# First full macaron block kernel (MoE FFN, causal linear attention, MoE FFN) in hand-synchronised Bass

A Trainium2 kernel in raw Bass, reviewed for correctness before it was run.

## The reference

~~~python
import numpy as np
import jax
import jax.numpy as jnp
def _softmax(x, axis=-1):
    return jax.nn.softmax(x, axis=axis)
def _gelu(x):
    return jax.nn.gelu(x, approximate=True)
def _silu(x):
    return jax.nn.silu(x)
def _sigmoid(x):
    return jax.nn.sigmoid(x)
def _layernorm(x, axis=-1, eps=1e-05):
    m = jnp.mean(x, axis=axis, keepdims=True)
    v = jnp.var(x, axis=axis, keepdims=True)
    return (x - m) / jnp.sqrt(v + eps)
def _scatter_add(tgt, idx, src, axis=0):
    return tgt.at[idx].add(src)
def _segment_sum(src, seg, n):
    return jax.ops.segment_sum(src, seg, n)
kernel_name = 'mk_macaron_d1_jaxref_r8_098fc4'
def setup_inputs(seed: int=0):
    np.random.seed(seed)
    _w = jnp.asarray
    def _L0_attn_setup():
        import jax, jax.numpy as jnp
        import numpy as np
        B, T, D = (8, 96, 128)
        H = 16
        DH = D // H
        ROPE_BASE = 10000.0
        def _rope_tables(length, dim, dtype):
            inv_freq = 1.0 / ROPE_BASE ** (jnp.arange(0, dim, 2, dtype=jnp.float32) / dim)
            ang = jnp.arange(length, dtype=jnp.float32)[:, None] * inv_freq[None, :]
            cos = jnp.concatenate([jnp.cos(ang), jnp.cos(ang)], axis=-1).astype(dtype)
            sin = jnp.concatenate([jnp.sin(ang), jnp.sin(ang)], axis=-1).astype(dtype)
            return (cos, sin)
        def _rotate_half(x):
            half = x.shape[-1] // 2
            return jnp.concatenate([-x[..., half:], x[..., :half]], axis=-1)
        def _apply_rope(x, cos, sin):
            return x * cos[None, None] + _rotate_half(x) * sin[None, None]
        key = jax.random.key(seed)
        kx, kw, kb = jax.random.split(key, 3)
        x = jax.random.normal(kx, (B, T, D), dtype=jnp.float32)
        bound = 1.0 / np.sqrt(D)
        W_qkv = jax.random.uniform(kw, (3 * D, D), dtype=jnp.float32, minval=-bound, maxval=bound)
        b_qkv = jax.random.uniform(kb, (3 * D,), dtype=jnp.float32, minval=-bound, maxval=bound)
        return {'x': x, 'W_qkv': W_qkv, 'b_qkv': b_qkv}
    _L0_attn_in = _L0_attn_setup()
    def _L0_ffn_setup():
        import jax, jax.numpy as jnp
        import numpy as np
        B, S, D = (2, 256, 128)
        E, G, K = (32, 8, 4)
        H, SH = (256, 256)
        CAP_FACTOR = 1.25
        def _l2norm(v):
            n = jnp.linalg.norm(v, axis=-1, keepdims=True)
            return v / jnp.maximum(n, 1e-12)
        key = jax.random.key(seed)
        ks = jax.random.split(key, 10)
        x = jax.random.normal(ks[0], (B, S, D), jnp.float32)
        group_centroids = jax.random.normal(ks[1], (G, D), jnp.float32) * 0.02
        expert_centroids = jax.random.normal(ks[2], (E, D), jnp.float32) * 0.02
        bias = jnp.zeros((E,), jnp.float32)
        sd_in = 1.0 / np.sqrt(D).astype(np.float32)
        sd_h = 1.0 / np.sqrt(H).astype(np.float32)
        wg = jax.random.normal(ks[3], (E, D, H), jnp.float32) * sd_in
        wu = jax.random.normal(ks[4], (E, D, H), jnp.float32) * sd_in
        wd = jax.random.normal(ks[5], (E, H, D), jnp.float32) * sd_h
        sg = jax.random.normal(ks[6], (D, SH), jnp.float32) * sd_in
        su = jax.random.normal(ks[7], (D, SH), jnp.float32) * sd_in
        sd_w = jax.random.normal(ks[8], (SH, D), jnp.float32) * sd_h
        return dict(x=x, group_centroids=group_centroids, expert_centroids=expert_centroids, bias=bias, wg=wg, wu=wu, wd=wd, sg=sg, su=su, sd=sd_w)
    _L0_ffn_in = _L0_ffn_setup()
    _d = {'L0_attn_x': _L0_attn_in['x'], 'L0_attn_W_qkv': _L0_attn_in['W_qkv'], 'L0_attn_b_qkv': _L0_attn_in['b_qkv'], 'L0_ffn_group_centroids': _L0_ffn_in['group_centroids'], 'L0_ffn_expert_centroids': _L0_ffn_in['expert_centroids'], 'L0_ffn_bias': _L0_ffn_in['bias'], 'L0_ffn_wg': _L0_ffn_in['wg'], 'L0_ffn_wu': _L0_ffn_in['wu'], 'L0_ffn_wd': _L0_ffn_in['wd'], 'L0_ffn_sg': _L0_ffn_in['sg'], 'L0_ffn_su': _L0_ffn_in['su'], 'L0_ffn_sd': _L0_ffn_in['sd']}
    _x0 = _d['L0_attn_x']
    _d['L0_attn_x'] = jax.random.normal(jax.random.fold_in(jax.random.key(seed), 1), (1, 2048, 128), dtype=_x0.dtype)
    del _x0
    return _d
def reference(L0_attn_x, L0_attn_W_qkv, L0_attn_b_qkv, L0_ffn_group_centroids, L0_ffn_expert_centroids, L0_ffn_bias, L0_ffn_wg, L0_ffn_wu, L0_ffn_wd, L0_ffn_sg, L0_ffn_su, L0_ffn_sd):
    def _L0_attn_ref(x, W_qkv, b_qkv):
        import jax, jax.numpy as jnp
        import numpy as np
        B, T, D = (8, 96, 128)
        H = 16
        DH = D // H
        ROPE_BASE = 10000.0
        def _rope_tables(length, dim, dtype):
            inv_freq = 1.0 / ROPE_BASE ** (jnp.arange(0, dim, 2, dtype=jnp.float32) / dim)
            ang = jnp.arange(length, dtype=jnp.float32)[:, None] * inv_freq[None, :]
            cos = jnp.concatenate([jnp.cos(ang), jnp.cos(ang)], axis=-1).astype(dtype)
            sin = jnp.concatenate([jnp.sin(ang), jnp.sin(ang)], axis=-1).astype(dtype)
            return (cos, sin)
        def _rotate_half(x):
            half = x.shape[-1] // 2
            return jnp.concatenate([-x[..., half:], x[..., :half]], axis=-1)
        def _apply_rope(x, cos, sin):
            return x * cos[None, None] + _rotate_half(x) * sin[None, None]
        batch, length, dim = x.shape
        qkv = x @ W_qkv.T + b_qkv
        q, k, v = jnp.split(qkv, 3, axis=-1)
        def to_heads(t):
            return t.reshape(batch, length, H, DH).transpose(0, 2, 1, 3)
        q, k, v = (to_heads(q), to_heads(k), to_heads(v))
        cos, sin = _rope_tables(length, DH, x.dtype)
        q = _apply_rope(q, cos, sin)
        k = _apply_rope(k, cos, sin)
        scores = jnp.einsum('bhtd,bhsd->bhts', q, k)
        mask = jnp.tril(jnp.ones((length, length), dtype=x.dtype))
        retention = scores * mask[None, None]
        out = jnp.einsum('bhts,bhsd->bhtd', retention, v)
        return out.transpose(0, 2, 1, 3).reshape(batch, length, dim)
    def _L0_ffn_ref(x, group_centroids, expert_centroids, bias, wg, wu, wd, sg, su, sd):
        import jax, jax.numpy as jnp
        import numpy as np
        B, S, D = (2, 256, 128)
        E, G, K = (32, 8, 4)
        H, SH = (256, 256)
        CAP_FACTOR = 1.25
        def _l2norm(v):
            n = jnp.linalg.norm(v, axis=-1, keepdims=True)
            return v / jnp.maximum(n, 1e-12)
        b, s, d = x.shape
        xf = x.reshape(-1, d)
        N = xf.shape[0]
        shared = jax.nn.silu(xf @ sg) * (xf @ su) @ sd
        xn = _l2norm(xf)
        group_scores = xn @ _l2norm(group_centroids).T
        n_top_groups = max(1, G // 2)
        _, top_group_idx = jax.lax.top_k(group_scores, n_top_groups)
        expert_scores = xn @ _l2norm(expert_centroids).T + bias
        expert_to_group = jnp.arange(E) // (E // G)
        sel = jnp.zeros((N, G), xf.dtype).at[jnp.arange(N)[:, None], top_group_idx].set(1.0)
        group_mask = sel[:, expert_to_group]
        masked = expert_scores * group_mask + (1.0 - group_mask) * -1000000000.0
        top_scores, top_idx = jax.lax.top_k(masked, K)
        gates = jax.nn.softmax(top_scores, axis=-1)
        capacity = max(1, int(N / E * K * CAP_FACTOR))
        flat_e = top_idx.reshape(-1)
        flat_g = gates.reshape(-1)
        tok = jnp.repeat(jnp.arange(N), K)
        onehot = jax.nn.one_hot(flat_e, E, dtype=jnp.int32)
        pos = jnp.cumsum(onehot, axis=0)[jnp.arange(N * K), flat_e] - 1
        keep = pos < capacity
        e_s = jnp.where(keep, flat_e, E)
        p_s = jnp.where(keep, pos, 0)
        buf = jnp.zeros((E + 1, capacity, d), xf.dtype).at[e_s, p_s].set(xf[tok])[:E]
        h = jax.nn.silu(jnp.einsum('ecd,edh->ech', buf, wg)) * jnp.einsum('ecd,edh->ech', buf, wu)
        out_e = jnp.einsum('ech,ehd->ecd', h, wd)
        gathered = out_e[flat_e, jnp.minimum(pos, capacity - 1)]
        contrib = gathered * (flat_g * keep.astype(xf.dtype))[:, None]
        routed = jnp.zeros_like(xf).at[tok].add(contrib)
        return (shared + routed).reshape(b, s, d)
    x = L0_attn_x
    x = x + 0.5 * _L0_ffn_ref(_layernorm(x, axis=-1), L0_ffn_group_centroids, L0_ffn_expert_centroids, L0_ffn_bias, L0_ffn_wg, L0_ffn_wu, L0_ffn_wd, L0_ffn_sg, L0_ffn_su, L0_ffn_sd)
    x = x + _L0_attn_ref(_layernorm(x, axis=-1), L0_attn_W_qkv, L0_attn_b_qkv)
    x = x + 0.5 * _L0_ffn_ref(_layernorm(x, axis=-1), L0_ffn_group_centroids, L0_ffn_expert_centroids, L0_ffn_bias, L0_ffn_wg, L0_ffn_wu, L0_ffn_wd, L0_ffn_sg, L0_ffn_su, L0_ffn_sd)
    return x
_drawn_inputs = setup_inputs
def setup_inputs(seed=0):
    import zlib
    import numpy as np
    out = dict(_drawn_inputs(seed))
    spreads = {'L0_ffn_bias': (0.0, 0.1)}
    factors = {}
    for name, (base, spread) in spreads.items():
        noise = np.random.default_rng([zlib.crc32(name.encode()), seed]).standard_normal(out[name].shape)
        drawn = base * np.exp(spread * noise) if base else spread * noise
        out[name] = jnp.asarray(drawn.astype(out[name].dtype))
    for name, factor in factors.items():
        out[name] = (out[name] * factor).astype(out[name].dtype)
    return out
~~~

## The kernel

A first version; none has passed the check yet.

The kernel keeps the 2048×128 residual in SBUF and runs FFN, attention and FFN over four groups of four token tiles. Each FFN routes tokens by group-limited top-k and scatters rows with gate and destination into per-expert DRAM slots. It then runs 32 experts through a double-buffered pipeline and scatters the scaled results back to one row per token and choice. Attention is causal linear attention in 128-token chunks with a running block-diagonal k·v state. All ordering comes from cumulative semaphores whose wait values are computed from the loop registers.

~~~python
from contextlib import ExitStack
import numpy as np
import concourse.bass as bass
from concourse import mybir
F32 = mybir.dt.float32
U32 = mybir.dt.uint32
ALU = mybir.AluOpType
ACT = mybir.ActivationFunctionType
AX = mybir.AxisListType
P = 128
D = 128
TOKENS = 2048
TILES = TOKENS // P
GT = 4
GROUPS = TILES // GT
GW = GT * P
E = 32
NG = 8
EPG = E // NG
K = 4
H = 256
HC = H // P
CAP = max(1, int(TOKENS / E * K * 1.25))
FULL = CAP // P
REST = CAP - FULL * P
ST = FULL + 1
SLOTS = E * CAP
FAR = 1 << 16
ROW = D + 2
HEADS = 16
DH = D // HEADS
HB = 4
ROPE_BASE = 10000.0
LN_EPS = 1e-5
SIZES = [P] * FULL + [REST]
XB = 4
C_IDENT, C_TRI, C_STRICT, C_ONES, C_BLOCK = (i * P for i in range(5))
C_HEAD = 5 * P
C_IOTA = C_HEAD + HB
C_COS = C_IOTA + E
C_SIN = C_COS + TILES * DH
C_ALL = C_SIN + TILES * DH
def shape_constants():
    c = np.zeros((P, C_ALL), np.float32)
    i = np.arange(P)
    c[:, C_IDENT:C_IDENT + P] = i[:, None] == i[None, :]
    c[:, C_TRI:C_TRI + P] = i[:, None] <= i[None, :]
    c[:, C_STRICT:C_STRICT + P] = i[:, None] < i[None, :]
    c[:, C_ONES:C_ONES + P] = 1.0
    c[:, C_BLOCK:C_BLOCK + P] = i[:, None] // DH == i[None, :] // DH
    c[:, C_HEAD:C_HEAD + HB] = (i[:, None] // DH) % HB == np.arange(HB)[None, :]
    c[:, C_IOTA:C_IOTA + E] = np.arange(E)[None, :]
    freq = np.float32(1) / np.float32(ROPE_BASE) ** (np.arange(0, DH, 2, dtype=np.float32) / np.float32(DH))
    ang = np.arange(TOKENS, dtype=np.float32)[:, None] * freq[None, :]
    cos = np.concatenate([np.cos(ang), np.cos(ang)], 1)
    sin = np.concatenate([-np.sin(ang), np.sin(ang)], 1)
    for at, t in ((C_COS, cos), (C_SIN, sin)):
        c[:, at:at + TILES * DH] = t.reshape(TILES, P, DH).transpose(1, 0, 2).reshape(P, -1)
    place = (np.arange(TILES)[None, :, None] * P + i[:, None, None]) * K + np.arange(K)[None, None, :]
    return c, np.ascontiguousarray(place.reshape(P, TILES * K)).astype(np.uint32)
def macaron(nc, x, consts, places, wqkv, bqkv, cents, ebias, ew, sgu, sd, out):
    x_t = x.rearrange("(t p) d -> p t d", p=P)
    out_t = out.rearrange("(t p) d -> p t d", p=P)
    with ExitStack() as ctx:
        def sb(name, shape, dt=F32):
            return ctx.enter_context(nc.sbuf_tensor(name, shape, dt))
        def sem(name):
            return ctx.enter_context(nc.semaphore(name))
        slots = [nc.dram_tensor(f"slots{f}", [SLOTS, ROW], F32, kind="Internal").ap() for f in range(2)]
        routed = [nc.dram_tensor(f"routed{f}", [TOKENS * K, D], F32, kind="Internal").ap() for f in range(2)]
        bank = [ctx.enter_context(nc.psum_tensor(f"bank{i}", [P, 512], F32)) for i in range(8)]
        cst = sb("cst", [P, C_ALL])
        plc = sb("plc", [P, TILES * K], U32)
        w_qkv = sb("w_qkv", [P, 3 * D])
        b_qkv = sb("b_qkv", [P, 3 * D])
        cen = sb("cen", [NG + E, D])
        cen_sq = sb("cen_sq", [NG + E, D])
        cen_n = sb("cen_n", [NG + E, 4])
        cenT = sb("cenT", [P, NG + E])
        e_bias = sb("e_bias", [P, E])
        w_sgu = sb("w_sgu", [P, 2 * H])
        w_sd = sb("w_sd", [P, HC * D])
        zeros = sb("zeros", [P, 2048])
        empty = sb("empty", [P, 10 * ROW])
        xres = sb("xres", [P, TILES * D])
        st = sb("st", [P, GT, 6])
        mv = sb("mv", [P, GT, 2])
        ve = sb("ve", [P, GT])
        sq = sb("sq", [P, 2, GT])
        rs = sb("rs", [P, 2, GT])
        rn0 = sb("rn0", [P, GT])
        rn = sb("rn", [P, GT])
        xf = sb("xf", [P, GT, D])
        xfT = sb("xfT", [P, GW])
        gs = sb("gs", [P, HC, GW])
        hs = sb("hs", [P, HC, GW])
        sc = sb("sc", [P, GT, NG + E])
        es = sb("es", [P, GT, E])
        g8 = sb("g8", [P, GT, 8])
        gi8 = sb("gi8", [P, GT, 8], U32)
        gif = sb("gif", [P, GT, K])
        geq = sb("geq", [P, GT * K, NG])
        gm = sb("gm", [P, GT, NG])
        pen = sb("pen", [P, GT, NG])
        mk0 = sb("mk0", [P, GT * NG, EPG])
        mk = sb("mk", [P, GT * NG, EPG])
        v8 = sb("v8", [P, GT, 8])
        vi8 = sb("vi8", [P, GT, 8], U32)
        eif = sb("eif", [P, GT, K])
        dlt = sb("dlt", [P, GT, K])
        th = sb("th", [P, GT, K])
        num = sb("num", [P, GT, K])
        den = sb("den", [P, GT, K])
        rden = sb("rden", [P, GT, K])
        ex = sb("ex", [P, GT, K])
        sm = sb("sm", [P, GT])
        rsm = sb("rsm", [P, GT])
        oh = sb("oh", [P, GT * K, E])
        cnt = sb("cnt", [P, GT, E])
        seen = sb("seen", [P, GT + 1, E])
        pe_ = sb("pe_", [P, GT * K, E])
        pos = sb("pos", [P, GT * K])
        far = sb("far", [P, GT * K])
        slot0 = sb("slot0", [P, GT * K])
        slot = sb("slot", [P, GT * K], U32)
        rows = sb("rows", [P, GT, K, ROW])
        w_e = [sb(f"w_e{b}", [P, 3 * H]) for b in range(2)]
        xb = [sb(f"xb{b}", [P, ST, ROW]) for b in range(XB)]
        xbT = [sb(f"xbT{b}", [P, CAP]) for b in range(2)]
        eg = sb("eg", [P, HC, CAP])
        eh = [sb(f"eh{b}", [P, HC, CAP]) for b in range(2)]
        eo = [sb(f"eo{b}", [P, ST, D]) for b in range(2)]
        yk = sb("yk", [P, GT, K * D])
        y2 = sb("y2", [P, GT, 2 * D])
        y1 = sb("y1", [P, GT, D])
        qkv = [sb(f"qkv{b}", [P, 3 * D]) for b in range(2)]
        rc = sb("rc", [P, 2 * HEADS, DH])
        rr = sb("rr", [P, 2 * HEADS, DH])
        qk = [sb(f"qk{b}", [P, 2 * D]) for b in range(2)]
        qkT = [sb(f"qkT{b}", [P, 2 * P]) for b in range(2)]
        qx = sb("qx", [P, HB, P])
        pr = sb("pr", [P, HB, 4 * P])
        kvm = sb("kvm", [P, D])
        state = sb("state", [P, D])
        ident = cst[:, C_IDENT:C_IDENT + P]
        tri = cst[:, C_TRI:C_TRI + P]
        strict = cst[:, C_STRICT:C_STRICT + P]
        ones = cst[:, C_ONES:C_ONES + P]
        block_mask = cst[:, C_BLOCK:C_BLOCK + P]
        head_mask = cst[:, C_HEAD:C_HEAD + HB]
        iota = cst[:, C_IOTA:C_IOTA + E]
        names = """consts_in small_in x_in empty_set empty_sent0 zeros_sent0 slots_sent routed_sent
            empty_sent1 zeros_sent1 cen_in cen_square cen_root cen_inv0 cen_inv cen_scaled cen_turned cenT_ready
            stats mean_var var_eps var_inv sq_ready roots xf_ready xf_turned xfT_ready
            norm_floor norm_inv router_out gates_up shared_gate shared_hidden shared_out base_ready
            scores_n es_ready g_top g_idx g_idxf g_eq g_mask g_pen mk_half mk_ready v_top v_idx v_idxf
            delta tanh_ready e_num e_den e_rden e_exp e_sum e_rsum hot count seen_ready prefix_out
            pos_part pos_ready far_ready slot_half slot_ready rows_x rows_gate
            x_turned xT_ready e_gate_out e_up_out e_gate_act e_hidden e_down e_scaled
            yk_in y_pairs y_sum x1_ready qkv_out qkv_biased rope_parts rope_ready qk_turned qkT_ready
            qx_ready score_out masked attn_out kv_out x2_ready kv_masked state_ready out_sent""".split()
        S = {n: sem(n) for n in names}
        passed = {e: sem(f"passed_{n}") for n, e in (("dve", nc.vector.engine), ("pool", nc.gpsimd.engine))}
        s_w = [sem(f"weights_in{b}") for b in range(2)]
        s_xb = [sem(f"slots_in{b}") for b in range(XB)]
        s_sc = [sem(f"results_sent{b}") for b in range(XB)]
        block = ctx.enter_context(nc.Block())
        def bc(ap, axis, n):
            shape = list(ap.shape)
            shape.insert(axis, n)
            return ap.unsqueeze(axis).to_broadcast(shape)
        def expert(f, i, d):
            return XB * i + (E * f + d)
        def sent_count(f, i, d):
            return (i + (E // XB * f + d // XB + 1)) * (16 * ST)
        def wait_alone(eng, name, value):
            eng.wait_ge(S[name], value)
            eng.sem_inc(passed[eng.engine], 1)
        def xres_of(g):
            return xres[:, bass.ds(g * GW, GW)].rearrange("p (j d) -> p j d", j=GT)
        def ln_pass(f, g, second=True):
            return g if f == 0 else GROUPS + 2 * g + (1 if second else 0)
        @block.vector
        def _(dve):
            def norm(n, g, ready):
                xr = xres_of(g)
                ready()
                for j in range(GT):
                    i = nc.vector.bn_stats(st[:, j, :], xr[:, j, :])
                i.then_inc(S["stats"], 1)
                wait_alone(dve, "stats", n + 1)
                for j in range(GT):
                    i = nc.vector.bn_aggr(mv[:, j, :], st[:, j, :])
                i.then_inc(S["mean_var"], 1)
                dve.wait_ge(S["mean_var"], n + 1)
                nc.vector.tensor_scalar(ve[:], mv[:, :, 1], LN_EPS, None, ALU.add).then_inc(S["var_eps"], 1)
                dve.wait_ge(S["var_eps"], n + 1)
                nc.vector.reciprocal(sq[:, 0, :], ve[:]).then_inc(S["var_inv"], 1)
                dve.wait_ge(S["var_inv"], n + 1)
                nc.vector.scalar_tensor_tensor(out=sq[:, 1, :], in0=mv[:, :, 1], scalar=float(D), in1=sq[:, 0, :],
                                               op0=ALU.mult, op1=ALU.mult).then_inc(S["sq_ready"], 1)
                dve.wait_ge(S["roots"], n + 1)
                for j in range(GT):
                    nc.vector.tensor_scalar(xf[:, j, :], xr[:, j, :], mv[:, j, 0:1], rs[:, 0, j:j + 1],
                                            ALU.subtract, ALU.mult).then_inc(S["xf_ready"], 1)
            def route(q, n, g):
                nc.vector.tensor_scalar(rn0[:], rs[:, 1, :], 1e-12, None, ALU.max).then_inc(S["norm_floor"], 1)
                dve.wait_ge(S["norm_floor"], q + 1)
                nc.vector.reciprocal(rn[:], rn0[:]).then_inc(S["norm_inv"], 1)
                dve.wait_ge(S["norm_inv"], q + 1)
                dve.wait_ge(S["router_out"], q + 1)
                nc.vector.tensor_tensor(sc[:], bank[1][:, 0:GT * (NG + E)].rearrange("p (j e) -> p j e", j=GT),
                                        bc(rn[:], 2, NG + E), ALU.mult).then_inc(S["scores_n"], 1)
                dve.wait_ge(S["scores_n"], q + 1)
                nc.vector.tensor_tensor(es[:], sc[:, :, NG:], bc(e_bias[:], 1, GT), ALU.add).then_inc(S["es_ready"], 1)
                for j in range(GT):
                    i = nc.vector.max(g8[:, j, :], sc[:, j, 0:NG])
                i.then_inc(S["g_top"], 1)
                wait_alone(dve, "g_top", q + 1)
                for j in range(GT):
                    i = nc.vector.max_index(gi8[:, j, :], g8[:, j, :], sc[:, j, 0:NG])
                i.then_inc(S["g_idx"], 1)
                dve.wait_ge(S["g_idx"], q + 1)
                nc.vector.tensor_copy(gif[:], gi8[:, :, 0:K]).then_inc(S["g_idxf"], 1)
                dve.wait_ge(S["g_idxf"], q + 1)
                nc.vector.tensor_tensor(geq[:], bc(gif[:].rearrange("p j k -> p (j k)"), 2, NG),
                                        bc(iota[:, 0:NG], 1, GT * K), ALU.is_equal).then_inc(S["g_eq"], 1)
                dve.wait_ge(S["g_eq"], q + 1)
                nc.vector.tensor_reduce(gm[:], geq[:].rearrange("p (j k) g -> p j g k", k=K), AX.X,
                                        ALU.add).then_inc(S["g_mask"], 1)
                dve.wait_ge(S["g_mask"], q + 1)
                nc.vector.tensor_scalar(pen[:], gm[:], 1e9, -1e9, ALU.mult, ALU.add).then_inc(S["g_pen"], 1)
                dve.wait_ge(S["es_ready"], q + 1)
                nc.vector.tensor_tensor(mk0[:], es[:].rearrange("p j (g e) -> p (j g) e", e=EPG),
                                        bc(gm[:].rearrange("p j g -> p (j g)"), 2, EPG), ALU.mult).then_inc(S["mk_half"], 1)
                dve.wait_ge(S["mk_half"], q + 1)
                dve.wait_ge(S["g_pen"], q + 1)
                nc.vector.tensor_tensor(mk[:], mk0[:], bc(pen[:].rearrange("p j g -> p (j g)"), 2, EPG),
                                        ALU.add).then_inc(S["mk_ready"], 1)
                wait_alone(dve, "mk_ready", q + 1)
                mkj = mk[:].rearrange("p (j g) e -> p j (g e)", j=GT)
                for j in range(GT):
                    i = nc.vector.max(v8[:, j, :], mkj[:, j, :])
                i.then_inc(S["v_top"], 1)
                wait_alone(dve, "v_top", q + 1)
                for j in range(GT):
                    i = nc.vector.max_index(vi8[:, j, :], v8[:, j, :], mkj[:, j, :])
                i.then_inc(S["v_idx"], 1)
                nc.vector.tensor_tensor(dlt[:], v8[:, :, 0:K], v8[:, :, 0:1].to_broadcast([P, GT, K]),
                                        ALU.subtract).then_inc(S["delta"], 1)
                dve.wait_ge(S["v_idx"], q + 1)
                nc.vector.tensor_copy(eif[:], vi8[:, :, 0:K]).then_inc(S["v_idxf"], 1)
                dve.wait_ge(S["v_idxf"], q + 1)
                nc.vector.tensor_tensor(oh[:], bc(eif[:].rearrange("p j k -> p (j k)"), 2, E),
                                        bc(iota, 1, GT * K), ALU.is_equal).then_inc(S["hot"], 1)
                dve.wait_ge(S["hot"], q + 1)
                nc.vector.tensor_reduce(cnt[:], oh[:].rearrange("p (j k) e -> p j e k", k=K), AX.X,
                                        ALU.add).then_inc(S["count"], 1)
                dve.wait_ge(S["count"], q + 1)
                dve.wait_ge(S["seen_ready"], (GT + 1) * q)
                for j in range(GT):
                    nc.vector.tensor_tensor(seen[:, j + 1, :], seen[:, j, :], cnt[:, j, :],
                                            ALU.add).then_inc(S["seen_ready"], 1)
                    dve.wait_ge(S["seen_ready"], (GT + 1) * q + j + 1)
                dve.wait_ge(S["tanh_ready"], q + 1)
                nc.vector.tensor_scalar(num[:], th[:], 1.0, None, ALU.add).then_inc(S["e_num"], 1)
                nc.vector.tensor_scalar(den[:], th[:], -1.0, 1.0, ALU.mult, ALU.add).then_inc(S["e_den"], 1)
                dve.wait_ge(S["e_den"], q + 1)
                nc.vector.reciprocal(rden[:], den[:]).then_inc(S["e_rden"], 1)
                dve.wait_ge(S["e_num"], q + 1)
                dve.wait_ge(S["e_rden"], q + 1)
                nc.vector.tensor_tensor(ex[:], num[:], rden[:], ALU.mult).then_inc(S["e_exp"], 1)
                dve.wait_ge(S["e_exp"], q + 1)
                nc.vector.tensor_reduce(sm[:], ex[:], AX.X, ALU.add).then_inc(S["e_sum"], 1)
                dve.wait_ge(S["e_sum"], q + 1)
                nc.vector.reciprocal(rsm[:], sm[:]).then_inc(S["e_rsum"], 1)
                dve.wait_ge(S["prefix_out"], q + 1)
                nc.vector.tensor_tensor(
                    pe_[:].rearrange("p (j k) e -> p j k e", k=K), oh[:].rearrange("p (j k) e -> p j k e", k=K),
                    bc(bank[2][:, 0:GT * E].rearrange("p (j e) -> p j e", j=GT), 2, K),
                    ALU.mult).then_inc(S["pos_part"], 1)
                dve.wait_ge(S["pos_part"], q + 1)
                nc.vector.tensor_copy(seen[:, 0, :], seen[:, GT, :]).then_inc(S["seen_ready"], 1)
                nc.vector.tensor_reduce(pos[:], pe_[:], AX.X, ALU.add).then_inc(S["pos_ready"], 1)
                dve.wait_ge(S["pos_ready"], q + 1)
                nc.vector.tensor_scalar(far[:], pos[:], float(CAP), float(FAR), ALU.is_ge, ALU.mult).then_inc(S["far_ready"], 1)
                nc.vector.scalar_tensor_tensor(out=slot0[:], in0=eif[:].rearrange("p j k -> p (j k)"), scalar=float(CAP),
                                               in1=pos[:], op0=ALU.mult, op1=ALU.add).then_inc(S["slot_half"], 1)
                dve.wait_ge(S["far_ready"], q + 1)
                dve.wait_ge(S["slot_half"], q + 1)
                dve.wait_ge(S["slots_sent"], q * (16 * GT * K))
                nc.vector.tensor_tensor(slot[:], slot0[:], far[:], ALU.add).then_inc(S["slot_ready"], 1)
                dve.wait_ge(S["e_rsum"], q + 1)
                nc.vector.scalar_tensor_tensor(out=rows[:, :, :, D], in0=ex[:], scalar=0.5,
                                                   in1=rsm[:].unsqueeze(2).to_broadcast([P, GT, K]),
                                                   op0=ALU.mult, op1=ALU.mult)
                nc.vector.tensor_copy(rows[:].bitcast(U32)[:, :, :, D + 1],
                                      plc[:, bass.ds(g * (GT * K), GT * K)].rearrange("p (j k) -> p j k", j=GT)
                                      ).then_inc(S["rows_gate"], 1)
            def shared(q, g):
                dve.wait_ge(S["gates_up"], q + 1)
                for c in range(HC):
                    dve.wait_ge(S["shared_gate"], HC * q + c + 1)
                    nc.vector.tensor_tensor(hs[:, c, :], gs[:, c, :], bank[5 + c][:], ALU.mult).then_inc(S["shared_hidden"], 1)
                dve.wait_ge(S["shared_out"], q + 1)
                xr = xres_of(g)
                nc.vector.scalar_tensor_tensor(out=xr.rearrange("p j d -> p (j d)"), in0=bank[7][:], scalar=0.5,
                                               in1=xr.rearrange("p j d -> p (j d)"), op0=ALU.mult,
                                               op1=ALU.add).then_inc(S["base_ready"], 1)
            def experts(f):
                with dve.Fori(0, E // 2) as i:
                    for b in range(2):
                        e = E * f + 2 * i + b
                        dve.wait_ge(S["e_gate_act"], e + 1)
                        dve.wait_ge(S["e_up_out"], e + 1)
                        for c in range(HC):
                            m = nc.vector.tensor_tensor(eh[b][:, c, :], eg[:, c, :], bank[3 + c][:, 0:CAP], ALU.mult)
                        m.then_inc(S["e_hidden"], 1)
            def combine(f, g):
                n = GROUPS * f + g
                dve.wait_ge(S["yk_in"], 16 * (n + 1))
                nc.vector.tensor_tensor(y2[:], yk[:, :, 0:2 * D], yk[:, :, 2 * D:], ALU.add).then_inc(S["y_pairs"], 1)
                dve.wait_ge(S["y_pairs"], n + 1)
                nc.vector.tensor_tensor(y1[:], y2[:, :, 0:D], y2[:, :, D:], ALU.add).then_inc(S["y_sum"], 1)
                dve.wait_ge(S["y_sum"], n + 1)
                dve.wait_ge(S["base_ready"], GROUPS * (f + 1))
                xr = xres_of(g)
                nc.vector.tensor_tensor(xr, xr, y1[:], ALU.add).then_inc(S["x1_ready"], 1)
            def bias_rope(g, j):
                t = GT * g + j
                b = j % 2
                dve.wait_ge(S["qkv_out"], t + 1)
                nc.vector.tensor_tensor(qkv[b][:], bank[1][:, 0:3 * D], b_qkv[:], ALU.add).then_inc(S["qkv_biased"], 1)
                dve.wait_ge(S["qkv_biased"], t + 1)
                v = qkv[b][:, 0:2 * D].rearrange("p (h e) -> p h e", e=DH)
                cs = cst[:, bass.ds(t * DH + C_COS, DH)]
                sn = cst[:, bass.ds(t * DH + C_SIN, DH)]
                hf = DH // 2
                nc.vector.tensor_tensor(rc[:], v, bc(cs, 1, 2 * HEADS), ALU.mult)
                nc.vector.tensor_tensor(rr[:, :, 0:hf], v[:, :, hf:], bc(sn[:, 0:hf], 1, 2 * HEADS), ALU.mult)
                nc.vector.tensor_tensor(rr[:, :, hf:], v[:, :, 0:hf], bc(sn[:, hf:], 1, 2 * HEADS),
                                        ALU.mult).then_inc(S["rope_parts"], 1)
                dve.wait_ge(S["rope_parts"], t + 1)
                nc.vector.tensor_tensor(qk[b][:], rc[:].rearrange("p h e -> p (h e)"), rr[:].rearrange("p h e -> p (h e)"),
                                        ALU.add).then_inc(S["rope_ready"], 1)
            def attention(g):
                bias_rope(g, 0)
                for j in range(GT):
                    t = GT * g + j
                    b = j % 2
                    dve.wait_ge(S["qkT_ready"], t + 1)
                    nc.vector.tensor_tensor(qx[:], bc(qkT[b][:, 0:P], 1, HB), bc(head_mask, 2, P),
                                            ALU.mult).then_inc(S["qx_ready"], 1)
                    for h in range(4):
                        dve.wait_ge(S["score_out"], 4 * t + h + 1)
                        nc.vector.tensor_tensor(pr[:, h, :].rearrange("p (h t) -> p h t", h=HB),
                                                bank[4 + h][:].rearrange("p (h t) -> p h t", h=HB),
                                                bc(tri, 1, HB), ALU.mult).then_inc(S["masked"], 1)
                    if j + 1 < GT:
                        bias_rope(g, j + 1)
                    dve.wait_ge(S["kv_out"], t + 1)
                    nc.vector.tensor_tensor(kvm[:], bank[0][:, 0:D], block_mask, ALU.mult).then_inc(S["kv_masked"], 1)
                    dve.wait_ge(S["attn_out"], t + 1)
                    xj = xres[:, bass.ds(t * D, D)]
                    nc.vector.tensor_tensor(xj, xj, bank[3][:, 0:D], ALU.add).then_inc(S["x2_ready"], 1)
                    dve.wait_ge(S["kv_masked"], t + 1)
                    nc.vector.tensor_tensor(state[:], state[:], kvm[:], ALU.add).then_inc(S["state_ready"], 1)
            nc.vector.memset(empty[:], 0.0).then_inc(S["empty_set"], 1)
            nc.vector.memset(zeros[:], 0.0).then_inc(S["empty_set"], 1)
            nc.vector.memset(seen[:], 0.0).then_inc(S["empty_set"], 1)
            nc.vector.memset(state[:], 0.0).then_inc(S["empty_set"], 1)
            dve.wait_ge(S["empty_set"], 4)
            nc.vector.memset(empty[:].bitcast(U32).rearrange("p (n r) -> p n r", r=ROW)[:, :, D + 1], FAR).then_inc(S["empty_set"], 1)
            dve.wait_ge(S["cen_in"], 16)
            nc.vector.tensor_tensor_reduce(cen_sq[:], cen[:], cen[:], 1.0, 0.0, ALU.mult, ALU.add,
                                           cen_n[:, 0:1]).then_inc(S["cen_square"], 1)
            dve.wait_ge(S["cen_root"], 1)
            nc.vector.tensor_scalar(cen_n[:, 2:3], cen_n[:, 1:2], 1e-12, None, ALU.max).then_inc(S["cen_inv0"], 1)
            dve.wait_ge(S["cen_inv0"], 1)
            nc.vector.reciprocal(cen_n[:, 3:4], cen_n[:, 2:3]).then_inc(S["cen_inv"], 1)
            dve.wait_ge(S["cen_inv"], 1)
            nc.vector.tensor_scalar(cen_sq[:], cen[:], cen_n[:, 3:4], None, ALU.mult).then_inc(S["cen_scaled"], 1)
            dve.wait_ge(S["cen_turned"], 1)
            nc.vector.tensor_copy(cenT[:], bank[2][:, 0:NG + E]).then_inc(S["cenT_ready"], 1)
            dve.wait_ge(S["consts_in"], 32)
            dve.wait_ge(S["small_in"], 16 * 5)
            dve.wait_ge(S["x_in"], 16)
            with dve.Fori(0, GROUPS) as g:
                n = q = g
                def ready():
                    dve.wait_ge(S["xf_turned"], n)
                    wait_alone(dve, "rows_x", q)
                norm(n, g, ready)
                route(q, n, g)
                shared(q, g)
            experts(0)
            dve.wait_ge(S["seen_ready"], (GT + 1) * GROUPS)
            nc.vector.memset(seen[:, 0, :], 0.0).then_inc(S["empty_set"], 1)
            dve.wait_ge(S["empty_set"], 6)
            with dve.Fori(0, GROUPS) as g:
                q = GROUPS + g
                combine(0, g)
                n = GROUPS + 2 * g
                def ready():
                    dve.wait_ge(S["x1_ready"], g + 1)
                    dve.wait_ge(S["xf_turned"], n)
                    wait_alone(dve, "rows_x", q)
                norm(n, g, ready)
                attention(g)
                n2 = n + 1
                def ready():
                    dve.wait_ge(S["x2_ready"], GT * (g + 1))
                    wait_alone(dve, "xf_turned", n2)
                norm(n2, g, ready)
                route(q, n2, g)
                shared(q, g)
            experts(1)
            with dve.Fori(0, GROUPS) as g:
                combine(1, g)
        @block.scalar
        def _(act):
            def roots(n):
                act.wait_ge(S["sq_ready"], n + 1)
                nc.scalar.activation(rs[:], sq[:], ACT.Sqrt).then_inc(S["roots"], 1)
            def turn(n, used):
                act.wait_ge(S["xf_turned"], n + 1)
                used()
                nc.scalar.activation(xfT[:], bank[0][:], ACT.Copy).then_inc(S["xfT_ready"], 1)
            def route(q, n):
                act.wait_ge(S["xf_ready"], GT * (n + 1))
                for c in range(HC):
                    act.wait_ge(S["gates_up"], q + 1)
                    act.wait_ge(S["shared_hidden"], HC * q)
                    nc.scalar.activation(gs[:, c, :], bank[3 + c][:], ACT.Silu).then_inc(S["shared_gate"], 1)
                act.wait_ge(S["delta"], q + 1)
                nc.scalar.activation(th[:], dlt[:], ACT.Tanh, scale=0.5).then_inc(S["tanh_ready"], 1)
                act.wait_ge(S["slots_sent"], q * (16 * GT * K))
                for j in range(GT):
                    i = nc.scalar.activation(rows[:, j, :, 0:D], bc(xf[:, j, :], 1, K), ACT.Copy)
                i.then_inc(S["rows_x"], 1)
            def turn_x(f, i, d):
                e = expert(f, i, d)
                act.wait_ge(S["x_turned"], e + 1)
                act.wait_ge(S["e_up_out"], e - 1 if d else E * f)
                nc.scalar.activation(xbT[d % 2][:], bank[0][:, 0:CAP], ACT.Copy).then_inc(S["xT_ready"], 1)
            def gate(f, i, d):
                e = expert(f, i, d)
                act.wait_ge(S["e_gate_out"], e + 1)
                act.wait_ge(S["e_hidden"], e)
                for c in range(HC):
                    a = nc.scalar.activation(eg[:, c, :], bank[1 + c][:, 0:CAP], ACT.Silu)
                a.then_inc(S["e_gate_act"], 1)
            def scale(f, i, d):
                e = expert(f, i, d)
                act.wait_ge(S["e_down"], e + 1)
                act.wait_ge(s_sc[(d - 2) % XB], sent_count(f, i, d - 2))
                for t, m in enumerate(SIZES):
                    a = nc.scalar.activation(eo[d % 2][0:m, t, :], bank[5 + d % 2][0:m, t * D:(t + 1) * D], ACT.Copy,
                                             scale=xb[d % XB][0:m, t, D:D + 1])
                a.then_inc(S["e_scaled"], 1)
            def experts(f):
                turn_x(f, 0, 0)
                turn_x(f, 0, 1)
                gate(f, 0, 0)
                def step(i, d):
                    if not (isinstance(i, int) and XB * i + d + 1 >= E):
                        turn_x(f, i, d + 1)
                    gate(f, i, d)
                    scale(f, i, d - 1)
                with act.Fori(0, E // XB - 1) as i:
                    for d in range(1, XB + 1):
                        step(i, d)
                for d in range(1, XB):
                    step(E // XB - 1, d)
                scale(f, E // XB - 1, XB - 1)
            act.wait_ge(S["cen_square"], 1)
            nc.scalar.activation(cen_n[:, 1:2], cen_n[:, 0:1], ACT.Sqrt).then_inc(S["cen_root"], 1)
            with act.Fori(0, GROUPS) as g:
                roots(g)
                turn(g, lambda: act.wait_ge(S["gates_up"], g))
                route(g, g)
            experts(0)
            with act.Fori(0, GROUPS) as g:
                n = GROUPS + 2 * g
                roots(n)
                turn(n, lambda: act.wait_ge(S["gates_up"], GROUPS + g))
                for j in range(GT):
                    t = GT * g + j
                    act.wait_ge(S["qk_turned"], t + 1)
                    nc.scalar.activation(qkT[j % 2][:], bank[2][:, 0:2 * P], ACT.Copy).then_inc(S["qkT_ready"], 1)
                roots(n + 1)
                turn(n + 1, lambda: act.wait_ge(S["qkv_out"], GT * (g + 1)))
                route(GROUPS + g, n + 1)
            experts(1)
        @block.tensor
        def _(pe):
            def turn(n):
                pe.wait_ge(S["xfT_ready"], n)
                for j in range(GT):
                    pe.wait_ge(S["xf_ready"], GT * n + j + 1)
                    i = nc.tensor.transpose(bank[0][:, j * P:(j + 1) * P], xf[:, j, :], ident)
                i.then_inc(S["xf_turned"], 1)
            def route(q, n):
                pe.wait_ge(S["xfT_ready"], n + 1)
                for j in range(GT):
                    w = NG + E
                    i = nc.tensor.matmul(bank[1][:, j * w:(j + 1) * w], xfT[:, j * P:(j + 1) * P], cenT[:],
                                         start=True, stop=True)
                i.then_inc(S["router_out"], 1)
                for c in range(2 * HC):
                    i = nc.tensor.matmul(bank[3 + c][:], w_sgu[:, c * P:(c + 1) * P], xfT[:], start=True, stop=True)
                i.then_inc(S["gates_up"], 1)
                prefix(q)
                for j in range(GT):
                    for c in range(HC):
                        pe.wait_ge(S["shared_hidden"], HC * q + HC)
                        i = nc.tensor.matmul(bank[7][:, j * D:(j + 1) * D], hs[:, c, j * P:(j + 1) * P],
                                             w_sd[:, c * D:(c + 1) * D], start=(c == 0), stop=(c == HC - 1))
                i.then_inc(S["shared_out"], 1)
            def prefix(q):
                pe.wait_ge(S["seen_ready"], (GT + 1) * q + GT)
                nc.tensor.matmul(bank[2][:, 0:GT * E], strict, cnt[:].rearrange("p j e -> p (j e)"), start=True, stop=False)
                nc.tensor.matmul(bank[2][:, 0:GT * E], ones, seen[:, 0:GT, :].rearrange("p j e -> p (j e)"),
                                 start=False, stop=True).then_inc(S["prefix_out"], 1)
            def turn_x(f, i, d):
                e = expert(f, i, d)
                pe.wait_ge(s_xb[d % XB], (i + (E // XB * f + d // XB + 1)) * 32)
                pe.wait_ge(S["xT_ready"], e)
                for t, m in enumerate(SIZES):
                    a = nc.tensor.transpose(bank[0][:, t * P:t * P + m], xb[d % XB][0:m, t, 0:D], ident[0:m, 0:m])
                a.then_inc(S["x_turned"], 1)
            def gate_up(f, i, d):
                e = expert(f, i, d)
                w = w_e[d % 2]
                pe.wait_ge(s_w[d % 2], (i * (XB // 2) + (E // 2 * f + d // 2 + 1)) * 16)
                pe.wait_ge(S["xT_ready"], e + 1)
                pe.wait_ge(S["e_gate_act"], e)
                for c in range(2 * HC):
                    if c == HC:
                        pe.wait_ge(S["e_hidden"], e)
                    a = nc.tensor.matmul(bank[1 + c][:, 0:CAP], w[:, c * P:(c + 1) * P], xbT[d % 2][:], start=True, stop=True)
                    if c == HC - 1:
                        a.then_inc(S["e_gate_out"], 1)
                a.then_inc(S["e_up_out"], 1)
            def down(f, i, d):
                e = expert(f, i, d)
                pe.wait_ge(S["e_hidden"], e + 1)
                pe.wait_ge(S["e_scaled"], e)
                for t, m in enumerate(SIZES):
                    for c in range(HC):
                        a = nc.tensor.matmul(bank[5 + d % 2][0:m, t * D:(t + 1) * D], eh[d % 2][:, c, t * P:t * P + m],
                                             w_e[d % 2][:, 2 * H + c * D:2 * H + (c + 1) * D],
                                             start=(c == 0), stop=(c == HC - 1))
                a.then_inc(S["e_down"], 1)
            def experts(f):
                turn_x(f, 0, 0)
                turn_x(f, 0, 1)
                gate_up(f, 0, 0)
                def step(i, d):
                    if not (isinstance(i, int) and XB * i + d + 1 >= E):
                        turn_x(f, i, d + 1)
                    gate_up(f, i, d)
                    down(f, i, d - 1)
                with pe.Fori(0, E // XB - 1) as i:
                    for d in range(1, XB + 1):
                        step(i, d)
                for d in range(1, XB):
                    step(E // XB - 1, d)
                down(f, E // XB - 1, XB - 1)
            def qkv_of(g, n, j):
                t = GT * g + j
                pe.wait_ge(S["qkv_biased"], t)
                i = nc.tensor.matmul(bank[1][:, 0:3 * D], xfT[:, j * P:(j + 1) * P], w_qkv[:], start=True, stop=True)
                i.then_inc(S["qkv_out"], 1)
            def attention(g, n):
                pe.wait_ge(S["xfT_ready"], n + 1)
                qkv_of(g, n, 0)
                for j in range(GT):
                    t = GT * g + j
                    b = j % 2
                    pe.wait_ge(S["rope_ready"], t + 1)
                    pe.wait_ge(S["qkT_ready"], t)
                    nc.tensor.transpose(bank[2][:, 0:P], qk[b][:, 0:D], ident)
                    nc.tensor.transpose(bank[2][:, P:2 * P], qk[b][:, D:], ident).then_inc(S["qk_turned"], 1)
                    if j + 1 < GT:
                        qkv_of(g, n, j + 1)
                    pe.wait_ge(S["kv_masked"], t)
                    nc.tensor.matmul(bank[0][:, 0:D], qk[b][:, D:], qkv[b][:, 2 * D:], start=True,
                                     stop=True).then_inc(S["kv_out"], 1)
                    pe.wait_ge(S["qx_ready"], t + 1)
                    for h in range(4):
                        pe.wait_ge(S["masked"], 4 * t)
                        nc.tensor.matmul(bank[4 + h][:], qkT[b][32 * h:32 * h + 32, P:2 * P],
                                         qx[32 * h:32 * h + 32, :, :].rearrange("p h t -> p (h t)"), start=True,
                                         stop=True).then_inc(S["score_out"], 1)
                    pe.wait_ge(S["x2_ready"], t)
                    pe.wait_ge(S["state_ready"], t)
                    nc.tensor.matmul(bank[3][:, 0:D], qkT[b][:, 0:P], state[:], start=True, stop=True)
                    for h in range(HEADS):
                        if h % HB == 0:
                            pe.wait_ge(S["masked"], 4 * t + h // HB + 1)
                        i = nc.tensor.matmul(bank[3][:, h * DH:(h + 1) * DH],
                                             pr[:, h // HB, (h % HB) * P:(h % HB + 1) * P],
                                             qkv[b][:, 2 * D + h * DH:2 * D + (h + 1) * DH],
                                             start=False, stop=True, skip_group_check=True)
                    i.then_inc(S["attn_out"], 1)
            pe.wait_ge(S["consts_in"], 32)
            pe.wait_ge(S["empty_set"], 5)
            pe.wait_ge(S["cen_scaled"], 1)
            nc.tensor.transpose(bank[2][:, 0:NG + E], cen_sq[:], ident[0:NG + E, 0:NG + E]).then_inc(S["cen_turned"], 1)
            pe.wait_ge(S["cenT_ready"], 1)
            pe.wait_ge(S["small_in"], 16 * 5)
            with pe.Fori(0, GROUPS) as g:
                turn(g)
                route(g, g)
            pe.wait_ge(S["base_ready"], GROUPS)
            experts(0)
            pe.wait_ge(S["e_scaled"], E)
            with pe.Fori(0, GROUPS) as g:
                n = GROUPS + 2 * g
                turn(n)
                attention(g, n)
                turn(n + 1)
                pe.wait_ge(S["x2_ready"], GT * (g + 1))
                route(GROUPS + g, n + 1)
            pe.wait_ge(S["base_ready"], 2 * GROUPS)
            experts(1)
        @block.gpsimd
        def _(pool):
            def dispatch(f, q):
                pool.wait_ge(S["rows_gate"], q + 1)
                wait_alone(pool, "rows_x", q + 1)
                for j in range(GT):
                    for k in range(K):
                        pool.indirect_dma_start(
                            slots[f], bass.IndirectOffsetOnAxis(ap=slot[:, j * K + k:j * K + k + 1], axis=0),
                            rows[:, j, k, :], None, bounds_check=last_slot, oob_is_err=False).then_inc(S["slots_sent"], 16)
            def results(f, i, d):
                wait_alone(pool, "e_scaled", expert(f, i, d) + 1)
                for t, m in enumerate(SIZES):
                    pool.indirect_dma_start(
                        routed[f], bass.IndirectOffsetOnAxis(ap=xb[d][:].bitcast(U32)[0:m, t, D + 1:D + 2], axis=0),
                        eo[d % 2][0:m, t, :], None, bounds_check=last_place, oob_is_err=False).then_inc(s_sc[d], 16)
            last_slot = pool.to_reg(SLOTS - 1)
            last_place = pool.to_reg(TOKENS * K - 1)
            pool.wait_ge(S["empty_sent0"], 16 * 8)
            with pool.Fori(0, GROUPS) as g:
                dispatch(0, g)
            pool.wait_ge(S["zeros_sent0"], 16 * 4)
            with pool.Fori(0, E // XB) as i:
                for d in range(XB):
                    results(0, i, d)
            pool.wait_ge(S["empty_sent1"], 16 * 8)
            with pool.Fori(0, GROUPS) as g:
                dispatch(1, GROUPS + g)
            pool.wait_ge(S["zeros_sent1"], 16 * 4)
            with pool.Fori(0, E // XB) as i:
                for d in range(XB):
                    results(1, i, d)
        @block.sync
        def _(sp):
            def load_weights(b, e):
                sp.dma_start(w_e[b][:], ew[bass.ds(e, 1), :, :].rearrange("e p n -> (e p) n")).then_inc(s_w[b], 16)
            def load_slots(f, b, e):
                src = slots[f]
                sp.dma_start(xb[b][:, 0:FULL, :], src[bass.ds(e * CAP, FULL * P), :].rearrange("(t p) r -> p t r", p=P)
                             ).then_inc(s_xb[b], 16)
                sp.dma_start(xb[b][0:REST, FULL, :], src[bass.ds(e * CAP + FULL * P, REST), :]).then_inc(s_xb[b], 16)
            def fill(f):
                a = slots[f].rearrange("(c p n) r -> c p (n r)", p=P, n=10)
                z = routed[f].rearrange("(c p n) d -> c p (n d)", p=P, n=16)
                for c in range(SLOTS // (10 * P)):
                    sp.dma_start(a[c], empty[:]).then_inc(S[f"empty_sent{f}"], 16)
                for c in range(TOKENS * K // (16 * P)):
                    sp.dma_start(z[c], zeros[:]).then_inc(S[f"zeros_sent{f}"], 16)
            sp.dma_start(cen[:], cents).then_inc(S["cen_in"], 16)
            sp.dma_start(cst[:], consts).then_inc(S["consts_in"], 16)
            sp.dma_start(plc[:], places).then_inc(S["consts_in"], 16)
            sp.dma_start(xres[:].rearrange("p (t d) -> p t d", t=TILES), x_t).then_inc(S["x_in"], 16)
            sp.dma_start(w_sgu[:], sgu).then_inc(S["small_in"], 16)
            sp.dma_start(w_sd[:].rearrange("p (c d) -> p c d", c=HC), sd.rearrange("(c p) d -> p c d", p=P)).then_inc(S["small_in"], 16)
            sp.dma_start(w_qkv[:], wqkv).then_inc(S["small_in"], 16)
            sp.dma_start(b_qkv[:], bqkv.to_broadcast([P, 3 * D])).then_inc(S["small_in"], 16)
            sp.dma_start(e_bias[:], ebias.to_broadcast([P, E])).then_inc(S["small_in"], 16)
            sp.wait_ge(S["empty_set"], 5)
            fill(0)
            fill(1)
            for f in range(2):
                load_weights(0, 0)
                load_weights(1, 1)
                sp.wait_ge(S["slots_sent"], 16 * K * TILES * (f + 1))
                for d in range(XB):
                    load_slots(f, d, d)
                def step(i, d):
                    if not (isinstance(i, int) and XB * i + d + 2 >= E):
                        sp.wait_ge(S["e_down"], expert(f, i, d) + 1)
                        load_weights(d % 2, expert(0, i, d) + 2)
                    if not isinstance(i, int):
                        sp.wait_ge(s_sc[d], sent_count(f, i, d))
                        load_slots(f, d, expert(0, i, d) + XB)
                with sp.Fori(0, E // XB - 1) as i:
                    for d in range(XB):
                        step(i, d)
                for d in range(2):
                    step(E // XB - 1, d)
                for d in range(XB):
                    sp.wait_ge(s_sc[d], 16 * ST * (E // XB) * (f + 1))
                with sp.Fori(0, GROUPS) as g:
                    sp.wait_ge(S["y_pairs"], g + GROUPS * f)
                    sp.dma_start(yk[:], routed[f][bass.ds(g * (GW * K), GW * K), :].rearrange("(j p k) d -> p j (k d)", p=P, k=K)
                                 ).then_inc(S["yk_in"], 16)
                    if f:
                        sp.wait_ge(S["x1_ready"], g + (GROUPS + 1))
                        sp.dma_start(out_t[:, bass.ds(g * GT, GT), :], xres_of(g)).then_inc(S["out_sent"], 16)
            sp.wait_ge(S["out_sent"], 16 * GROUPS)
def kernel(L0_attn_x, L0_attn_W_qkv, L0_attn_b_qkv, L0_ffn_group_centroids, L0_ffn_expert_centroids, L0_ffn_bias,
           L0_ffn_wg, L0_ffn_wu, L0_ffn_wd, L0_ffn_sg, L0_ffn_su, L0_ffn_sd):
    import concourse.bacc as bacc
    from concourse.bass_utils import run_bass_kernel_spmd
    n = np.asarray
    consts, places = shape_constants()
    wd = n(L0_ffn_wd).reshape(E, HC, P, D).transpose(0, 2, 1, 3).reshape(E, P, HC * D)
    ins = {
        "x": n(L0_attn_x).reshape(TOKENS, D),
        "consts": consts,
        "places": places,
        "wqkv": n(L0_attn_W_qkv).T,
        "bqkv": n(L0_attn_b_qkv).reshape(1, 3 * D),
        "cents": np.concatenate([n(L0_ffn_group_centroids), n(L0_ffn_expert_centroids)], 0),
        "ebias": n(L0_ffn_bias).reshape(1, E),
        "ew": np.concatenate([n(L0_ffn_wg), n(L0_ffn_wu), wd], 2),
        "sgu": np.concatenate([n(L0_ffn_sg), n(L0_ffn_su)], 1),
        "sd": n(L0_ffn_sd),
    }
    ins = {k: np.ascontiguousarray(v) for k, v in ins.items()}
    nc = bacc.Bacc("TRN2", target_bir_lowering=False, num_devices=1)
    args = {k: nc.dram_tensor(k, v.shape, mybir.dt.from_np(v.dtype), kind="ExternalInput").ap() for k, v in ins.items()}
    args["out"] = nc.dram_tensor("out", (TOKENS, D), F32, kind="ExternalOutput").ap()
    macaron(nc, **args)
    r = run_bass_kernel_spmd(nc, [ins], core_ids=[0])
    return r.results[0]["out"].reshape(1, TOKENS, D)
~~~

## The check

The check is the build for the chip, then a run in the instruction-level simulator with its race detector on. The run must end, and the outputs must be finite and agree with the reference within bounds. The ways it can end:

A. it passes
B. a data race: two accesses to the same memory (SBUF, PSUM or DRAM) that nothing orders, a PSUM bank conflict among them
C. a semaphore race: a wait that different increments can meet, or an increment or clear that is not ordered with a wait and can change what the wait sees
D. deadlock or hang: instructions wait on each other for ever, whether the build finds the cycle, the simulator stops, or the run times out
E. NaN or inf turns up in an output or on the way
F. wrong values: finite, but they differ from the reference by more than the check allows
G. a read of memory that was never written or still holds another tile's data, or an access out of bounds
H. the build refuses the kernel: no space, an operand or instruction that the hardware rules do not allow, or a check of the builder such as low-precision accumulation
I. the chip stops the program with an error

## The review, before the run

**Scatter DMAs (least trusted).** `dispatch` issues 16 indirect DMAs into `slots[f]` with nothing between them, and `results` issues three per expert into `routed[f]`.
- Real addresses are disjoint. A slot is `e*CAP + pos`, with `pos` an exclusive count per expert, and places are `token*K + k`.
- Overflow rows get +65536, above `last_slot` = 10239. Empty rows carry `FAR`, above `last_place` = 8191. Both are skipped.
- Only a detector that charges the whole destination tensor to each scatter would object.
- The fills are ordered before them by `empty_sent{f}` (8×16) and `zeros_sent{f}` (4×16).

**Scatter counts.** `slots_sent` gains 256 per group. DVE and ACT wait for `q*256` before rewriting `slot` and `rows`, and SP waits for 1024·(f+1). `s_sc[d]` gains 48 per expert. For d=0, `sent_count(f,i,-2)` gives `(i+8f)*48` on `s_sc[2]`, which is expert e−2, the last user of that `eo` buffer. No later increment can meet an earlier wait.

**Expert pipeline.**
- `xb[d]` is reloaded after `s_sc[d]`, which follows the transpose, the scale read and the offset read.
- `w_e` is reloaded after `e_down`. In f=1 the full `s_sc` wait covers the first two loads.
- `xbT` waits `e_up_out >= e-1`, and `eg` waits `e_hidden >= e`.
- `eh[b]` is rewritten after `e_up_out` e+1, which PE reaches only after `down(e-2)`.
- Banks 0, 1–2, 3–4 and 5–6 are released by `xT_ready`, `e_gate_act`, `e_hidden` and `e_scaled`.
- Trip counts close. The loop turns experts up to 29 and the tail turns 30 and 31. Weights reach 29 in the loop, then 30 and 31. `s_w` gains 16 loads per buffer per pass, and `s_xb` eight pairs.
- No cycle: SP blocked on expert e's results needs only weights through e+1 and slots through e+2, all already issued.

**Routing.**
- Each DVE read after write has its own wait; the Trainium skill's VectorE page says the drain alone does not make this safe.
- `seen_ready` advances five per group. PE waits `5q+4`, and `seen[:,0]` is copied only after `prefix_out`.
- The second pass clears `seen[:,0]` after value 20, under `empty_set` 6.
- `xf` is rewritten after `xf_turned` and `rows_x`. `xfT` is rewritten after `gates_up` or `qkv_out` 4(g+1).

**Attention.**
- `qkv[b]` and `qk[b]` for t+1 are written after DVE has waited `attn_out` t, so tile t−1 is finished.
- `qkT[b]` is rewritten after `qk_turned` t+1, behind all PE reads of t−2.
- `kvm` has no direct wait before reuse. `score_out` follows `qx_ready`, which DVE raises after the previous state add, so the order holds.
- `state` is updated after `attn_out`. Its own earlier write is covered because PE waited `state_ready`.
- Bank 3 opens with `start=True` over 128 columns, and head matmuls add with `start=False`. This matches the written-bit rule on the Trainium skill's PSUM page.
- Score matmuls at rows 0, 32, 64 and 96 go to separate banks 4–7.
- Bank 0 passes from transpose to k·v and back through `xfT_ready`, `kv_masked` and the next `xf_ready`.

**Values and layout.**
- The squared norm is `D·var/(var+eps)`, and exp is `(1+tanh(d/2))/(1−tanh(d/2))` with small d≤0.
- `pen` is exactly 0 for chosen groups. `strict` and `ones@seen` give the reference's token-major positions.
- RoPE signs, head mask, causal `tri`, the `wd` packing and the `(j p k)` gather agree with the reference.
- A near-tied top-k could flip, but fp32 makes that unlikely.

**Space and uninitialised reads.** SBUF use is under about 120 KiB per partition, PSUM uses exactly eight banks, and there are about 106 semaphores. The unwritten halves of `xb` and `eo` are never read, because accesses use `0:m`. DRAM scratch is fully filled first. No Vector instruction takes two PSUM inputs.

**Build.** Remaining doubts are register-valued waits, a fp32 matmul at start partition 96, `tensor_tensor_reduce` argument order, and ACT Copy with a pointer scale. `wait_alone` precedes `bn_stats`, `bn_aggr`, the second `max`, both `max_index` groups and the indirect DMAs consistently. The first `max` has another instruction between it and its wait.

Chances: A 55%, B 15%, C 4%, D 4%, E 1%, F 8%, G 2%, H 10%, I 1%.

Forecast: A

## The result

The version passed the check.

## Why

The pass says that the run ended, the race detector raised nothing and the outputs agreed with the reference. No earlier try and no run with a part removed is shown, so the reasons below come from the code. Each variation named is not run.

**Expert scatter and empty rows.** `fill` writes every slot row before dispatch, with a gate of 0 and `FAR` in the last column.
- 65536 lies above `last_place` (8191), so a row no token claimed is skipped by `bounds_check`. With 0 there, all such rows would have aimed at `routed` row 0, token 0's first choice.
- An overflowing choice gets a slot of at least 65536, above `last_slot` (10239). Its `routed` row keeps the zero from `fill`, as the reference's `keep` demands. Without `far`, position 320 of one expert would be row 0 of the next.

**Reuse of `eo`.** `scale` waits on `s_sc[(d - 2) % XB]` for `sent_count(f, i, d - 2)`. One expert adds 48.
- At d=0 the floor division `-2 // 4` is −1, so the value is `(i+8f)*48`. That is the results of expert 4i−2 within the pass, or nothing new at i=0.
- Division that rounds toward zero would have given `(i+8f+1)*48`, the results of expert 4i+2. ACT has not scaled that expert yet, so it would have waited for its own later work.

**Loads and slots.** SP waits for `e_down` of e before loading weights e+2, and for `s_sc` of e before loading slots e+4. Expert e's results need `down(e)`, which PE issues after `turn_x` of e+2 and `gate_up` of e+1. Those loads went out in earlier steps or before the loop, so SP's waits close no cycle.

**Running counts.** `seen_ready` gains four in the j loop and one for the copy of `seen[:, GT, :]`, five a group. PE's `(GT + 1) * q + GT` therefore falls after the fourth addition, and the copy comes only after `prefix_out`. After pass one, DVE clears `seen[:, 0, :]`. Without that, pass two would start from the first pass's counts and could reject, as over capacity, choices that the reference keeps.

**Bank 3 in attention.** The state product opens 128 columns with `start=True`, and the 16 head matmuls use `start=False`, so each adds to its eight columns. `start=True` on the heads would have overwritten the state product and lost all earlier chunks.

**Attention buffers.** Tile t+1's `qkv` and `qk` reuse tile t−1's buffers. DVE had already waited for `attn_out` to reach t, the end of tile t−1. PE waits for `state_ready` t before reading `state`, and DVE adds tile t to it only after that tile's `attn_out`, so exactly tiles 0 to t−1 are in it.

**Router numbers.** `pen` is `gm*1e9 - 1e9`, exactly 0 for a chosen group. The tanh form of the exponential is good because score differences here are small; a very negative difference would lose digits in `1 + tanh`.

**Not settled.** The run shows neither how finely the detector tracks indirect destinations nor whether any expert passed 320 rows. It does not say how close any top-k choice came to a tie, nor which waits are redundant.

## On a chip

Nothing shown ran on a chip, so timing stays open. The Trainium skill's "ScalarE: Activation LUTs" page gives Sqrt a loose error budget (58 ULP measured on [1,2)), and here Sqrt feeds the normalisation ahead of a top-k, where a near tie could choose another expert than the reference does.

## The review in hindsight

The forecast was right. The step that decided it was following each shared buffer through the expert pipeline with real counts, above all `sent_count(f,i,-2)` giving `(i+8f)*48` on `s_sc[2]`, and then checking which loads SP had already issued when it blocks.

The largest doubt was the scatter DMAs. The review showed the real addresses to be disjoint and kept 15% for a data race, with a detector that charges the whole tensor as the objection it named. The run shows that this detector did not object. The build doubts it left open, such as the `tensor_tensor_reduce` arguments and the matmul at partition 96, are closed by the run and not by its reading.

Two places could be firmer. "after DVE has waited `attn_out` t" is right with t as the counter value, as its "so tile t−1 is finished" shows: `bias_rope(g, j + 1)` stands before the wait for t+1, so a reader who takes it as tile t's own wait would be misled. Several orders, such as `slot` before `rows_gate`, also rest on DVE finishing in program order. The `kvm` line uses that without saying so.

## What to carry to other kernels

In a hand-synchronised pipeline, write each wait as "which trip's increment meets this value", and work out the first and last trips with numbers, negative offsets and floor division included. For every ring of buffers, name the last reader and find the wait that follows it, even when that wait reaches the writer through another engine. Where scatters use out-of-range indices to drop rows, check that the filler value, the overflow value and each bound agree, and that the destination is filled first. For sums built from several matmuls in one PSUM bank, check that only the first one starts the group, and that no other matmul with `start=True` goes to that bank, in a 32-partition quadrant that the group uses, while the group is open.
